# A change to a kernel

A Trainium2 kernel in raw Bass. Each change is traced through the code before it is run; then its result is given, and at the end why.

## The inputs

From the reference program:

~~~python
kernel_name = 'mk_gnn_preln_d4_gnn_r8_9f9e7b'
~~~

The reference program's inputs, by name, type and shape:

~~~text
x: float32 [512, 512]
src: int32 [16384]
dst: int32 [16384]
L0_gnn_Wq: float32 [512, 512]
L0_gnn_bq: float32 [512]
L0_gnn_Wk: float32 [512, 512]
L0_gnn_bk: float32 [512]
L0_gnn_Wv: float32 [512, 512]
L0_gnn_bv: float32 [512]
L0_gnn_Wo: float32 [512, 512]
L0_gnn_bo: float32 [512]
L0_gnn_W1: float32 [512, 1024]
L0_gnn_b1: float32 [1024]
L0_gnn_W2: float32 [1024, 512]
L0_gnn_b2: float32 [512]
L0_gnn_g1: float32 [512]
L0_gnn_be1: float32 [512]
L0_gnn_g2: float32 [512]
L0_gnn_be2: float32 [512]
L1_gnn_wc: float32 [512, 512]
L1_gnn_wn: float32 [512, 512]
L1_gnn_bias: float32 [512]
L2_gnn_gate_W: float32 [512, 4]
L2_gnn_gate_b: float32 [4]
L2_gnn_Wl: float32 [4, 2, 512, 512]
L2_gnn_bl: float32 [4, 2, 512]
L2_gnn_Wr: float32 [4, 2, 512, 512]
L3_gnn_W: float32 [512, 512]
L3_gnn_b: float32 [512]
~~~

## The kernel

This version passes the check below. Parts that the changes do not touch are left out, as marked.

~~~python
from contextlib import ExitStack
import numpy as np
import concourse.bass as bass
from concourse import mybir
from concourse.alu_op_type import AluOpType as ALU
ACT = mybir.ActivationFunctionType
F32 = mybir.dt.float32
F32R = mybir.dt.float32r
F16 = mybir.dt.float16
BF16 = mybir.dt.bfloat16
I32 = mybir.dt.int32
AX_X = mybir.AxisListType.X
P = 128
EPS = 1e-5
TOP_K = 2
def build(nc, d, out):
    N, D = d["x"].shape
    E = d["src"].shape[0]
    NT = N // P
    DT = D // P
    FT = 2 * D // P
    CH = E // P
    HEADS = 8
    HD = D // HEADS
    PAIRS = HEADS // 2
    EXPERTS = d["L2_gnn_gate_W"].shape[1]
    SCALE = float(HD) ** -0.5
    HN = N // 2
    STEPS = 2 * NT
    HALF = N // 2
    DIGIT = 6
    POOL_HEADS = 2
    UN = 8
    UW = 4
    RING = 32
    SEGMENTS = CH // RING
    FAR = 2.0 ** 100
    W_SCALE = 2.0 ** 9
    assert N == D == 512 and NT == DT == 4 and HD == 64 and CH % RING == 0 and RING % UN == 0
    at = [-(-nc.sbuf_base // 32) * 32]
    def region(size):
        start = at[0]
        at[0] += size
        return start
    def place(name, shape, dt, offset):
        return nc.alloc_sbuf_tensor_at(name, shape, dt, offset=offset)
    MAT = NT * D * 4
# ... lines 48 to 68 left out
    VZ = 3 * HD
# ... lines 70 to 104 left out
    def little(name, shape, dt=F32):
        start = small[0]
        size = int(np.prod(shape[1:])) * (2 if dt == BF16 else 4)
        small[0] += -(-size // 32) * 32
        return place(name, shape, dt, start)
# ... lines 110 to 145 left out
    def matrix(a, rows=slice(0, D), cols=slice(0, D)):
        return a[rows, cols].rearrange("(t p) n -> p t n", p=P)
# ... lines 148 to 152 left out
    FIRST_EXPERT = len(units)
# ... lines 154 to 158 left out
    W_LAST = len(units) - 1
# ... lines 160 to 167 left out
    def ln_no(k, t):
        return ln_order.index((k, t)) + 1
    out_order = [(k, t) for k in (LN0, LN3, LN4, LN5) for t in range(NT)]
    def ln_out_no(k, t):
        return out_order.index((k, t)) + 1
    T0, T1, T3, T4, T5 = range(5)
    def tr_no(k, t):
        return NT * k + t + 1
    ctx = ExitStack()
    with ctx:
        ps = ctx.enter_context(nc.psum_tensor("ps", [P, 8, 512], F32))
        def sem(name):
            return ctx.enter_context(nc.semaphore(name))
# ... lines 181 to 219 left out
        score_done, max_done, centred = sem("score_done"), sem("max_done"), sem("centred")
        exp_done, prob_done, p_hi_made, p_lo_made = sem("exp_done"), sem("prob_done"), sem("p_hi_made"), sem("p_lo_made")
        pv_done = sem("pv_done")
        att_hi_made, att_lo_made = sem("att_hi_made"), sem("att_lo_made")
# ... lines 224 to 252 left out
        def k_bank(j):
            return (4, 5, 6, 0)[j]
        def f32(t):
            return t.bitcast(F32)
        SLOT_BANK = (4, 6, 2)
        def slot_bank(i, g):
            return SLOT_BANK[(2 * i + g) % 3]
        def score_of(i, h):
            half = h // 2 % 2
            return ps[:, slot_bank(i, h // 4) + h % 2, half * HN:(half + 1) * HN]
        def group_scores(i, g):
            bank = slot_bank(i, g)
            return ps[:, bank:bank + 2, :].rearrange("p b (w n) -> p w b n", w=2)
        def scores_by_column(bank, banks):
            return ps[:, bank:bank + banks, :].rearrange("p b (w n) -> p n b w", w=2)
        def attended():
            return ps[:, 0:2, :].rearrange("p b (w n) -> p (b w) n", w=2)
        def probabilities(engine, i, heads):
            e = e_two[i % 2][:, heads]
            return engine.tensor_tensor(e, e, rsum[:, i % 2:i % 2 + 1, :].to_broadcast(list(e.shape)), ALU.mult)
# ... lines 273 to 280 left out
            def load_row(i):
                name, slot = rows_in[i]
                if i in row_free:
                    sp.wait_ge(*row_free[i])
                sp.dma_start(row[slot][:], d[name].unsqueeze(0).to_broadcast([P, D])).then_inc(row_in[slot], 16)
            def load_bl(e):
                if e >= 2:
                    sp.wait_ge(own_made, NT * (e - 1))
                sp.dma_start(row_bl[e % 2][:], d["L2_gnn_bl"][e, 1].unsqueeze(0).to_broadcast([P, D]))\
                  .then_inc(bl_in[e % 2], 16)
            def load_columns():
                with nc.allow_non_contiguous_dma("small per-partition vectors"):
                    for dst, src in ((bq, d["L0_gnn_bq"].rearrange("(j p) -> p j", p=P)),
                                     (bk, d["L0_gnn_bk"].rearrange("(j p) -> p j", p=P)),
                                     (b1[:], d["L0_gnn_b1"].rearrange("(j p) -> p j", p=P)),
                                     (gate_w[:], d["L2_gnn_gate_W"].rearrange("(t p) e -> p t e", p=P)),
                                     (gate_b[:], d["L2_gnn_gate_b"].unsqueeze(0).to_broadcast([P, EXPERTS]))):
                        sp.dma_start(dst, src).then_inc(cols_in, 16)
                    for e in range(EXPERTS):
                        sp.dma_start(bl0[:, e, :], d["L2_gnn_bl"][e, 0].rearrange("(j p) -> p j", p=P))\
                           .then_inc(cols_in, 16)
# ... lines 302 to 320 left out
        def _(gp):
# ... lines 322 to 331 left out
            def split_lo(u):
                gp.wait_ge(hi_made, u + 1)
                if u >= 2:
                    gp.wait_ge(*w_spent[u - 2])
                s = u % 2
                gp.tensor_tensor(w_lo[s][:, 0:2], stage[s][:, 0:2], f32(w_hi[s][:, 0:2]), ALU.subtract)
                gp.tensor_tensor(w_lo[s][:, 2:4], stage[s][:, 2:4], f32(w_hi[s][:, 2:4]), ALU.subtract)\
                  .then_inc(lo_made, 1)
            def rstd_of(k):
                for t in range(NT):
                    power(ln_no(k, t))
            def power(n):
                gp.wait_ge(ln_var, n)
                gp.tensor_tensor(rstd[:, n - 1:n], vareps[:, n - 1:n], half_neg, ALU.pow).then_inc(ln_rstd, 1)
            def add_row(i, t, target, done):
                slot = rows_in[i][1]
                if t == 0:
                    gp.wait_ge(row_in[slot], 16 * (1 + sum(s == slot for _, s in rows_in[:i])))
                ins = gp.tensor_tensor(target[:, t, :], target[:, t, :], row[slot][:], ALU.add)
                ins.then_inc(done, 1)
            def split_p_lo(i):
                for g in range(2):
                    gp.wait_ge(p_hi_made, 2 * i + g + 1)
                    if i >= 1:
                        gp.wait_ge(pv_done, 2 * i + g - 1)
                    heads = slice(g * HEADS // 2, (g + 1) * HEADS // 2)
                    gp.tensor_tensor(p_lo[:, heads], e_two[i % 2][:, heads], f32(p_hi[:, heads]),
                                     ALU.subtract).then_inc(p_lo_made, 1)
            rstd_of(LN0)
            split_lo(WQ)
            split_lo(WK)
            gp.wait_ge(tr_done, tr_no(T0, NT - 1))
            for t in range(NT):
                add_row(BO, t, h_sb, bo_added)
            split_lo(WV)
            gp.wait_ge(onehot_used, CH // UN)
            gp.memset(f32(vz_hi[:, :, :, HD:2 * HD]), 0.0).then_inc(vz_zero, 1)
            gp.memset(f32(vz_lo[:, :, :, HD:2 * HD]), 0.0).then_inc(vz_zero, 1)
            split_lo(WO)
            for i in range(STEPS):
                gp.wait_ge(rinv_made, i + 1)
                probabilities(gp, i, slice(HEADS - POOL_HEADS, HEADS)).then_inc(prob_pool, 1)
                split_p_lo(i)
                if i == 1:
                    split_lo(W1A)
            rstd_of(LN1)
            for t in range(NT):
                gp.wait_ge(tr_done, tr_no(T1, t))
                add_row(B2, t, h_sb, b2_added)
            gp.memset(ones[:], 1.0).then_inc(ones_made, 1)
            split_lo(W1B)
            for t in range(NT):
                add_row(BETA2, t, x_sb, be2_added)
            split_lo(W2A)
            split_lo(W2B)
            split_lo(WN)
            for k, t in ln_order[2 * NT:4 * NT]:
                power(ln_no(k, t))
            split_lo(WC)
            for t in range(NT):
                gp.wait_ge(ln_out, ln_out_no(LN3, t))
                add_row(BIAS1, t, x_sb, bias1_added)
            gp.wait_ge(pow_ask, 1)
            gp.tensor_tensor(isd[:], isd[:], half_neg.to_broadcast([P, NT]), ALU.pow).then_inc(pow_made, 1)
            split_lo(FIRST_EXPERT)
            rstd_of(LN4)
            for u in range(FIRST_EXPERT + 1, W_LAST + 1):
                split_lo(u)
            rstd_of(LN5)
        @block.scalar
        def _(act):
            def split_hi(u):
                act.wait_ge(stage_in[u % 2], 16 * (u // 2 + 1))
                if u >= 2:
                    act.wait_ge(*w_spent[u - 2])
                nc.scalar.activation(w_hi[u % 2][:], stage[u % 2][:], ACT.Copy).then_inc(hi_made, 1)
            def normalise(k, t, dst, src, func):
                n = ln_no(k, t)
                act.wait_ge(ln_scale, ln_out_no(k, t))
                nc.scalar.activation(dst[:, t, :], src[:, t, :], func, scale=rstd[:, n - 1:n],
                                     bias=shift[:, n - 1:n]).then_inc(ln_out, 1)
            def transposed_hi(k, bank, only=None):
                for t in range(NT) if only is None else [only]:
                    act.wait_ge(tr_done, tr_no(k, t))
                    nc.scalar.activation(T_hi[:, :, t * P:(t + 1) * P],
                                         ps[:, bank + t, :].rearrange("p (k n) -> p k n", k=DT),
                                         ACT.Copy).then_inc(tr_hi, 1)
            for t in range(NT):
                normalise(LN0, t, h_sb, x_sb, ACT.Relu)
                if t < 2:
                    split_hi(WQ + t)
            transposed_hi(T0, 0)
            act.wait_ge(cols_in, 16 * (5 + EXPERTS))
            for j in range(PAIRS):
                act.wait_ge(q_done, j + 1)
                nc.scalar.activation(q_hi[:, j, :], ps[:, j, :], ACT.Identity, bias=bq[:, j:j + 1])\
                  .then_inc(q_hi_made, 1)
            split_hi(WV)
            for j in range(PAIRS):
                act.wait_ge(k_done, j + 1)
                nc.scalar.activation(k_hi[:, j, :], ps[:, k_bank(j), :], ACT.Identity, bias=bk[:, j:j + 1])\
                  .then_inc(k_hi_made, 1)
            split_hi(WO)
            act.wait_ge(digits_made, 1)
            nc.scalar.activation(ct_hi[:], digits[:], ACT.Copy).then_inc(ct_hi_made, 1)
            for t in range(NT):
                act.wait_ge(v_sum, t + 1)
                nc.scalar.activation(vz_hi[:, t].rearrange("p j (w c) -> p j w c", w=3)[:, :, 0:3:2, :],
                                     tmp[:, t, :].rearrange("p (j w c) -> p j w c", j=PAIRS, w=2), ACT.Copy)\
                  .then_inc(v_hi_made, 1)
            split_hi(W1A)
            def exponentials(i):
                if i == 1:
                    act.wait_ge(v_lo_made, NT)
                if i >= 2:
                    act.wait_ge(p_lo_made, 2 * (i - 1))
                for g in range(2):
                    act.wait_ge(centred, 2 * i + g + 1)
                    heads = e_two[i % 2][:, g * HEADS // 2:(g + 1) * HEADS // 2]
                    nc.scalar.activation(heads.rearrange("p (w b) n -> p w b n", w=2), group_scores(i, g), ACT.Exp,
                                         scale=SCALE).then_inc(exp_done, 1)
            def attended_hi(half):
                act.wait_ge(pv_done, 2 * NT * (half + 1))
                nc.scalar.activation(T_hi[:, :, half * HN:(half + 1) * HN], attended(), ACT.Copy)\
                  .then_inc(att_hi_made, 1)
            exponentials(0)
            for i in range(STEPS):
                if i == NT:
                    attended_hi(0)
                if i + 1 < STEPS:
                    exponentials(i + 1)
                for g in range(2):
                    act.wait_ge(prob_done, 2 * i + g + 1)
                    if g:
                        act.wait_ge(prob_pool, i + 1)
                    if i >= 1:
                        act.wait_ge(pv_done, 2 * i + g - 1)
                    heads = slice(g * HEADS // 2, (g + 1) * HEADS // 2)
                    nc.scalar.activation(p_hi[:, heads], e_two[i % 2][:, heads], ACT.Copy).then_inc(p_hi_made, 1)
            attended_hi(1)
            for t in range(NT):
                act.wait_ge(c_tr, t + 1)
                nc.scalar.activation(c_hi[:, t, :], ps[:, t, :], ACT.Copy).then_inc(c_hi_made, 1)
            split_hi(W1B)
            transposed_hi(T1, 4)
            for j in range(FT):
                if j == DT:
                    split_hi(W2A)
                act.wait_ge(ff_done, j + 1)
                nc.scalar.activation(ff_hi[:, j, :], ps[:, j, :], ACT.Relu, bias=b1[:, j:j + 1])\
                  .then_inc(ff_hi_made, 1)
            split_hi(W2B)
            split_hi(WN)
            for t in range(NT):
                normalise(LN3, t, h_sb, x_sb, ACT.Relu)
                if t >= 1:
                    transposed_hi(T3, 4, t - 1)
            split_hi(WC)
            transposed_hi(T3, 4, NT - 1)
            for t in range(NT):
                act.wait_ge(beta_done, t + 1)
                nc.scalar.activation(R_hi[:, t, :], ps[:, t, :], ACT.Copy).then_inc(beta_hi_made, 1)
            split_hi(FIRST_EXPERT)
            split_hi(FIRST_EXPERT + 1)
            act.wait_ge(gamma_done, NT)
            for t in range(NT):
                normalise(LN4, t, h_sb, x_sb, ACT.Relu)
                act.wait_ge(ln_out, ln_out_no(LN4, t))
                nc.scalar.activation(R_hi[:, t, :], h_sb[:, t, :], ACT.Copy).then_inc(hr_hi_made, 1)
                if t >= 1:
                    transposed_hi(T4, 0, t - 1)
            transposed_hi(T4, 0, NT - 1)
            for j in range(DT):
                act.wait_ge(agg_sum, j + 1)
                nc.scalar.activation(agg_hi[:, j, :], tmp[:, j, :], ACT.Copy).then_inc(agg_hi_made, 1)
            act.wait_ge(gexp_ask, 1)
            nc.scalar.activation(gate[:], logit[:], ACT.Exp).then_inc(gexp_done, 1)
            for e in range(EXPERTS):
                u = FIRST_EXPERT + 4 * e
                split_hi(u + 2)
                for j in range(DT):
                    act.wait_ge(hid_done, DT * e + j + 1)
                    nc.scalar.activation(hid_hi[:, j, :], ps[:, j, :], ACT.Relu, bias=bl0[:, e, j:j + 1])\
                      .then_inc(hid_hi_made, 1)
                split_hi(u + 3)
                for t in range(NT):
                    act.wait_ge(z_done, NT * e + t + 1)
                    nc.scalar.activation(z_hi[:, t, :], ps[:, 4 + t, :], ACT.Copy).then_inc(z_hi_made, 1)
                split_hi(u + 4)
                if e < EXPERTS - 1:
                    split_hi(u + 5)
                for t in range(NT):
                    act.wait_ge(expert_sum, NT * e + t + 1)
                    nc.scalar.activation(part[:, t, :], part[:, t, :], ACT.Relu, scale=gate[:, t, e:e + 1])\
                      .then_inc(expert_out, 1)
            for t in range(NT):
                normalise(LN5, t, h_sb, x_sb, ACT.Relu)
                if t >= 1:
                    transposed_hi(T5, 0, t - 1)
            transposed_hi(T5, 0, NT - 1)
            for t in range(NT):
                act.wait_ge(H_made, t + 1)
                nc.scalar.activation(R_hi[:, t, :], tmp[:, t, :], ACT.Copy).then_inc(H_hi_made, 1)
            for t in range(NT):
                act.wait_ge(last_sum, t + 1)
                nc.scalar.activation(tmp[:, t, :], tmp[:, t, :], ACT.Relu, scale=isd[:, t:t + 1])\
                  .then_inc(last_relu, 1)
        @block.vector
        def _(v):
            order = [0]
            def link(ins):
                order[0] += 1
                ins.then_inc(dve, 1)
                v.wait_ge(dve, order[0])
            def norm_stats(k, t, src):
                n = ln_no(k, t)
                link(nc.vector.bn_stats(stats[:], src[:, t, :]))
                link(nc.vector.bn_aggr(moments[:, n - 1, :], stats[:]))
                nc.vector.tensor_scalar(vareps[:, n - 1:n], moments[:, n - 1, 1:2], EPS, None, ALU.add)\
                  .then_inc(ln_var, 1)
            def norm_shift(k, t):
                n = ln_no(k, t)
                v.wait_ge(ln_rstd, n)
                nc.vector.scalar_tensor_tensor(shift[:, n - 1:n], moments[:, n - 1, 0:1], -1.0, rstd[:, n - 1:n],
                                               ALU.mult, ALU.mult).then_inc(ln_scale, 1)
            def norm_scaled(k, t, gain):
                n = ln_no(k, t)
                v.wait_ge(ln_rstd, n)
                link(nc.vector.tensor_scalar(h_sb[:, t, :], h_sb[:, t, :], moments[:, n - 1, 0:1], rstd[:, n - 1:n],
                                             ALU.subtract, ALU.mult))
                link(nc.vector.tensor_tensor(h_sb[:, t, :], h_sb[:, t, :], gain[:], ALU.mult))
            def wait_row(i):
                slot = rows_in[i][1]
                v.wait_ge(row_in[slot], 16 * (1 + sum(s == slot for _, s in rows_in[:i])))
                return row[slot]
            def transposed_lo(k, bank, t):
                v.wait_ge(tr_hi, tr_no(k, t))
                cols = slice(t * P, (t + 1) * P)
                nc.vector.tensor_tensor(T_lo[:, :, cols], ps[:, bank + t, :].rearrange("p (k n) -> p k n", k=DT),
                                        f32(T_hi[:, :, cols]), ALU.subtract).then_inc(tr_lo, 1)
            for t in range(NT):
                v.wait_ge(x_in[t], 16)
                norm_stats(LN0, t, x_sb)
                if t >= 1:
                    norm_shift(LN0, t - 1)
# ... lines 577 to 590 left out
                        v.wait_ge(onehot_used, g + (first - RING) // UN + 1)
                    for s in range(UN):
                        c = g * UN + (first + s)
                        slot = g * UN + (first % RING + s)
                        nc.vector.tensor_scalar(one_dst[:, bass.ds(slot, 1), :].squeeze(1), iota_n[:, 0:HALF],
                                                edge_m[:, 1, bass.ds(c, 1)], None, ALU.is_equal)
                        last = nc.vector.tensor_scalar(one_src[:, bass.ds(slot, 1), :].squeeze(1), iota_n[:, 0:HALF],
                                                       edge_m[:, 0, bass.ds(c, 1)], edge_w[:, bass.ds(c, 1)],
                                                       ALU.is_equal, ALU.mult)
                    last.then_inc(onehot, 1)
            packed_one_hots(0, RING // 2)
            for t in range(NT):
                transposed_lo(T0, 0, t)
            packed_one_hots(RING // 2, RING // 2)
            packed_one_hots(RING, RING)
            v.wait_ge(cols_in, 16 * (5 + EXPERTS))
            for j in range(PAIRS):
                v.wait_ge(q_hi_made, j + 1)
                nc.vector.scalar_tensor_tensor(q_lo[:, j, :], ps[:, j, :], bq[:, j:j + 1], f32(q_hi[:, j, :]),
                                               ALU.add, ALU.subtract).then_inc(q_lo_made, 1)
            packed_one_hots(2 * RING, RING)
            for j in range(PAIRS):
                v.wait_ge(k_hi_made, j + 1)
                nc.vector.scalar_tensor_tensor(k_lo[:, j, :], ps[:, k_bank(j), :], bk[:, j:j + 1],
                                               f32(k_hi[:, j, :]), ALU.add, ALU.subtract).then_inc(k_lo_made, 1)
            packed_one_hots(3 * RING, RING)
            v.wait_ge(onehot_used, CH // UN)
            link(nc.vector.tensor_scalar(packed[:], ps[:, 7, :].rearrange("p (m n) -> p m n", m=2), W_SCALE, 2.0 ** 24,
                                         ALU.mult, ALU.min))
            for src_up in range(2):
                for dst_up in range(2):
                    shift_by = DIGIT * (dst_up + 2 * src_up)
                    last = nc.vector.tensor_scalar(
                        digits[:, 2 * dst_up:2 * dst_up + 2, src_up * HALF:(src_up + 1) * HALF], packed[:], shift_by,
                        2 ** DIGIT - 1 if shift_by < 3 * DIGIT else 2 ** 24 - 1, ALU.logical_shift_right,
                        ALU.bitwise_and)
            last.then_inc(digits_made, 1)
            v.wait_ge(digits_made, 1)
            link(nc.vector.tensor_reduce(in_deg[:], digits[:], AX_X, ALU.add))
            link(nc.vector.tensor_reduce(checked[:, 0:1], in_deg[:], AX_X, ALU.add))
            link(nc.vector.tensor_reduce(checked[:, 1:2], ps[:, 7, :], AX_X, ALU.max))
            link(nc.vector.tensor_scalar(checked[:, 1:2], checked[:, 1:2], 2.0 ** 24 / W_SCALE, -(2.0 ** 24), ALU.is_ge,
                                         ALU.mult))
            nc.vector.tensor_tensor(checked[:, 0:1], checked[:, 0:1], checked[:, 1:2], ALU.add).then_inc(total_ask, 1)
            nc.vector.tensor_scalar(no_edge[:], digits[:], 0.0, FAR, ALU.is_equal, ALU.mult)
            v.wait_ge(total_done, 1)
            nc.vector.tensor_scalar(slow_flag[0:1, :], ps[0:1, 7, 0:1], float(E), None, ALU.not_equal)\
              .then_inc(flag_made, 1)
            v.wait_ge(flag_made, 1)
            slow = v.value_load(slow_flag[0:1, 0:1], min_val=0, max_val=1)
            v.wait_ge(ct_hi_made, 1)
            with v.If(slow > 0):
                def whole_one_hots(s, c):
                    nc.vector.tensor_scalar(all_dst[:, s, :], iota_n[:], edge_f[:, 1, bass.ds(c, 1)], None,
                                            ALU.is_equal)
                    nc.vector.tensor_scalar(all_src[:, s, :], iota_n[:], edge_f[:, 0, bass.ds(c, 1)], None,
                                            ALU.is_equal).then_inc(all_onehot, 1)
                for s in range(UW):
                    whole_one_hots(s, s)
                with v.Fori(1, CH // UW) as g:
                    for s in range(UW):
                        v.wait_ge(all_used, g * UW + (s + 1 - UW))
                        whole_one_hots(s, g * UW + s)
                v.wait_ge(all_used, CH)
                nc.vector.tensor_copy(ct_hi[:], ps[:, 4:8, :]).then_inc(all_copied, 1)
                v.wait_ge(all_copied, 1)
                nc.vector.tensor_tensor(ct_lo[:], ps[:, 4:8, :], f32(ct_hi[:]), ALU.subtract)
                nc.vector.tensor_reduce(in_deg[:], ps[:, 4:8, :], AX_X, ALU.add)
                nc.vector.tensor_scalar(no_edge[:], ps[:, 4:8, :], 0.0, FAR, ALU.is_equal, ALU.mult)\
                  .then_inc(all_copied, 1)
                v.wait_ge(all_copied, 2)
            link(nc.vector.tensor_scalar(inv_in[:], in_deg[:], 1.0, None, ALU.max))
            nc.vector.reciprocal(inv_in[:], inv_in[:]).then_inc(ct_ready, 1)
            bv_row = wait_row(BV)
            for t in range(NT):
                v.wait_ge(v_done, t + 1)
                nc.vector.tensor_tensor(tmp[:, t, :], ps[:, t, :], bv_row[:], ALU.add).then_inc(v_sum, 1)
            def maxima(i):
                v.wait_ge(score_done, i + 1)
                if i >= 1:
                    v.wait_ge(centred, 2 * i)
                low, high = sorted(slot_bank(i, g) for g in range(2))
                if high == low + 2:
                    nc.vector.tensor_reduce(m_bf[:], scores_by_column(low, 4), mybir.AxisListType.XY, ALU.max)\
                      .then_inc(max_done, 1)
                else:
                    nc.vector.tensor_reduce(m_half[:, 0], scores_by_column(low, 2), mybir.AxisListType.XY, ALU.max)
                    link(nc.vector.tensor_reduce(m_half[:, 1], scores_by_column(high, 2), mybir.AxisListType.XY,
                                                 ALU.max))
                    nc.vector.tensor_tensor(m_bf[:], m_half[:, 0], m_half[:, 1], ALU.max).then_inc(max_done, 1)
            def attended_lo(half):
                cols = slice(half * HN, (half + 1) * HN)
                v.wait_ge(att_hi_made, half + 1)
                nc.vector.tensor_tensor(T_lo[:, :, cols], attended(), f32(T_hi[:, :, cols]),
                                        ALU.subtract).then_inc(att_lo_made, 1)
            maxima(0)
            for t in range(NT):
                v.wait_ge(v_hi_made, t + 1)
                hi, lo = (vz[:, t].rearrange("p j (w c) -> p j w c", w=3)[:, :, 0:3:2, :] for vz in (vz_hi, vz_lo))
                nc.vector.tensor_tensor(lo, tmp[:, t, :].rearrange("p (j w c) -> p j w c", j=PAIRS, w=2), f32(hi),
                                        ALU.subtract).then_inc(v_lo_made, 1)
            for i in range(STEPS):
                e = e_two[i % 2]
                if i + 1 < STEPS:
                    maxima(i + 1)
                if i == NT:
                    attended_lo(0)
                v.wait_ge(exp_done, 2 * (i + 1))
                r = rsum[:, i % 2, :]
                if i >= 2:
                    v.wait_ge(prob_done, 2 * (i - 1))
                    v.wait_ge(prob_pool, i - 1)
                link(nc.vector.tensor_reduce(r, e[:].rearrange("p h n -> p n h"), AX_X, ALU.add))
                nc.vector.reciprocal(r, r).then_inc(rinv_made, 1)
                v.wait_ge(rinv_made, i + 1)
                probabilities(nc.vector, i, slice(0, HEADS // 2)).then_inc(prob_done, 1)
                probabilities(nc.vector, i, slice(HEADS // 2, HEADS - POOL_HEADS)).then_inc(prob_done, 1)
            g1_row, be1_row = wait_row(GAMMA1), wait_row(BETA1)
            def h1_start(t):
                v.wait_ge(wo_done, t + 1)
                v.wait_ge(bo_added, t + 1)
                link(nc.vector.tensor_tensor(h_sb[:, t, :], ps[:, 4 + t, :], h_sb[:, t, :], ALU.add))
                norm_stats(LN1, t, h_sb)
            def h1_finish(t):
                norm_scaled(LN1, t, g1_row)
                nc.vector.tensor_tensor(h_sb[:, t, :], h_sb[:, t, :], be1_row[:], ALU.add).then_inc(h_ready, 1)
            h1_start(0)
            h1_start(1)
            attended_lo(1)
            h1_finish(0)
            h1_start(2)
            h1_finish(1)
            h1_start(3)
            h1_finish(2)
            transposed_lo(T1, 4, 0)
            h1_finish(3)
            for t in range(1, NT):
                transposed_lo(T1, 4, t)
            v.wait_ge(c_hi_made, NT)
            link(nc.vector.tensor_reduce(out_deg[:], f32(c_hi[:]), AX_X, ALU.add))
            for j in range(DT):
                v.wait_ge(ff_hi_made, j + 1)
                link(nc.vector.tensor_scalar(tmp[:, j, :], ps[:, j, :], b1[:, j:j + 1], 0.0, ALU.add, ALU.max))
                nc.vector.tensor_tensor(ff_lo[:, j, :], tmp[:, j, :], f32(ff_hi[:, j, :]),
                                        ALU.subtract).then_inc(ff_lo_made, 1)
            v.wait_ge(ff_lo_made, DT)
            for j in range(DT, FT):
                v.wait_ge(ff_hi_made, j + 1)
                link(nc.vector.tensor_scalar(tmp[:, j - DT, :], ps[:, j, :], b1[:, j:j + 1], 0.0, ALU.add, ALU.max))
                nc.vector.tensor_tensor(ff_lo[:, j, :], tmp[:, j - DT, :], f32(ff_hi[:, j, :]),
                                        ALU.subtract).then_inc(ff_lo_made, 1)
            with v.If(slow > 0):
                v.wait_ge(c_lo_tr, NT)
                nc.vector.tensor_copy(c_lo[:], ps[:, 4:8, :]).then_inc(c_lo_made, 1)
                v.wait_ge(c_lo_made, 1)
                nc.vector.tensor_reduce(inv_out[:], f32(c_lo[:]), AX_X, ALU.add).then_inc(c_lo_made, 1)
                v.wait_ge(c_lo_made, 2)
                nc.vector.tensor_tensor(out_deg[:], out_deg[:], inv_out[:], ALU.add).then_inc(c_lo_made, 1)
                v.wait_ge(c_lo_made, 3)
            link(nc.vector.reciprocal(no_edge_nan[:], out_deg[:]))
            link(nc.vector.tensor_scalar(no_edge_nan[:], no_edge_nan[:], 0.0, None, ALU.mult))
            link(nc.vector.tensor_scalar(out_deg[:], out_deg[:], 1.0, None, ALU.max))
            link(nc.vector.reciprocal(inv_out[:], out_deg[:]))
            nc.vector.tensor_scalar(isd[:], in_deg[:], 1.0, None, ALU.add).then_inc(pow_ask, 1)
            v.wait_ge(ff_lo_made, FT)
            for t in range(NT):
                nc.vector.tensor_scalar(tmp[:, t, 0:P], ident[:], inv_in[:, t:t + 1], None, ALU.mult)\
                  .then_inc(diag_made, 1)
            v.wait_ge(deg_done, 1)
            nc.vector.tensor_copy(inv_in_row[:], ps[:, 4, :]).then_inc(deg_made, 1)
            g2_row = wait_row(GAMMA2)
            def x1_finish(t):
                norm_scaled(LN2, t, g2_row)
                v.wait_ge(be2_added, t + 1)
                link(nc.vector.tensor_tensor(x_sb[:, t, :], x_sb[:, t, :], h_sb[:, t, :], ALU.add))
                norm_stats(LN3, t, x_sb)
            for t in range(NT):
                v.wait_ge(w2_done, t + 1)
                v.wait_ge(b2_added, t + 1)
                ins = nc.vector.tensor_tensor(h_sb[:, t, :], ps[:, t, :], h_sb[:, t, :], ALU.add)
                ins.then_inc(y2_read, 1)
                v.wait_ge(y2_read, t + 1)
                norm_stats(LN2, t, h_sb)
                if t >= 2:
                    norm_shift(LN3, t - 2)
                if t >= 1:
                    x1_finish(t - 1)
            norm_shift(LN3, NT - 2)
            transposed_lo(T3, 4, 0)
            x1_finish(NT - 1)
            norm_shift(LN3, NT - 1)
            for t in range(1, NT):
                transposed_lo(T3, 4, t)
            for t in range(NT):
                v.wait_ge(beta_hi_made, t + 1)
                nc.vector.tensor_tensor(R_lo[:, t, :], ps[:, t, :], f32(R_hi[:, t, :]), ALU.subtract)\
                  .then_inc(beta_lo_made, 1)
            v.wait_ge(cols_in, 16 * (5 + EXPERTS))
            link(nc.vector.tensor_copy(gw_hi[:], gate_w[:]))
            nc.vector.tensor_tensor(gw_lo[:], gate_w[:], f32(gw_hi[:]), ALU.subtract).then_inc(gate_split, 1)
            for t in range(NT):
                v.wait_ge(alpha_done, t + 1)
                v.wait_ge(bias1_added, t + 1)
                nc.vector.tensor_tensor(x_sb[:, t, :], ps[:, 4 + t, :], x_sb[:, t, :], ALU.add)\
                  .then_inc(alpha_added, 1)
            v.wait_ge(alpha_added, NT)
            def row_lo(t):
                v.wait_ge(hr_hi_made, t + 1)
                nc.vector.tensor_tensor(R_lo[:, t, :], h_sb[:, t, :], f32(R_hi[:, t, :]), ALU.subtract)\
                  .then_inc(hr_lo_made, 1)
            for t in range(NT + 3):
# ... lines 802 to 820 left out
            def over_experts(a):
                return a[:].unsqueeze(2).to_broadcast([P, NT, EXPERTS])
# ... lines 823 to 865 left out
                def add_expert(t):
                    v.wait_ge(expert_out, NT * e + t + 1)
                    ins = nc.vector.tensor_tensor(x_sb[:, t, :], x_sb[:, t, :], part[:, t, :], ALU.add)
                    ins.then_inc(x3_made, 1)
                    if e == EXPERTS - 1:
                        v.wait_ge(x3_made, NT * e + t + 1)
                        norm_stats(LN5, t, x_sb)
# ... lines 873 to 896 left out
            def finish(t):
                v.wait_ge(last_relu, t + 1)
                nc.vector.scalar_tensor_tensor(x_sb[:, t, :], tmp[:, t, :], no_edge_nan[:, t:t + 1], x_sb[:, t, :],
                                               ALU.add, ALU.add).then_inc(x4_made, 1)
# ... lines 901 to 907 left out
        def _(pe):
            def mm3(goal, a_hi, a_lo, b_hi, b_lo, start, stop, **kw):
                nc.tensor.matmul(goal, a_hi, b_hi, start=start, stop=False, **kw)
                nc.tensor.matmul(goal, a_hi, b_lo, start=False, stop=False, **kw)
                return nc.tensor.matmul(goal, a_lo, b_hi, start=False, stop=stop, **kw)
            def weights(u):
                pe.wait_ge(lo_made, u + 1)
                return w_hi[u % 2], w_lo[u % 2]
            def col(t):
                return slice(t * P, (t + 1) * P)
            def transposes(bank, t):
                for j in range(DT):
                    last = nc.tensor.transpose(ps[:, bank + t, col(j)], h_sb[:, t, col(j)], ident[:])
                last.then_inc(tr_done, 1)
            def rows_tile(bank, t, w, done):
                for k in range(DT):
                    last = mm3(ps[:, bank + t, :], T_hi[:, k, col(t)], T_lo[:, k, col(t)], w[0][:, k, :],
                               w[1][:, k, :], k == 0, k == DT - 1)
                last.then_inc(done, 1)
# ... lines 927 to 943 left out
            def count_segment(n):
                with pe.Fori(0, RING // UN) as g:
                    pe.wait_ge(onehot, g + (n * (RING // UN) + 1))
                    for s in range(UN):
                        rows = one_src[:, bass.ds(g * UN + s, 1), :].squeeze(1)
                        for m in range(2):
                            cols = one_dst[:, bass.ds(g * UN + s, 1), m * P:(m + 1) * P].squeeze(1)
                            last = nc.tensor.matmul(ps[:, 7, m * HALF:(m + 1) * HALF], cols, rows,
                                                    start=False, stop=False, skip_group_check=True)
                    last.then_inc(onehot_used, 1)
            for t in range(NT):
                pe.wait_ge(ln_out, ln_out_no(LN0, t))
                pe.wait_ge(consts, 4)
                transposes(0, t)
            pe.wait_ge(zero_made, 1)
            nc.tensor.matmul(ps[:, 7, :], zeros[:, 0:P], zeros[:], start=True, stop=False, skip_group_check=True)
            pe.wait_ge(tr_lo, tr_no(T0, NT - 1))
            hi, lo = weights(WQ)
            for j in range(DT):
                for k in range(DT):
                    last = mm3(ps[:, j, :], hi[:, k, col(j)], lo[:, k, col(j)], T_hi[:, k, :], T_lo[:, k, :],
                               k == 0, k == DT - 1)
                last.then_inc(q_done, 1)
            count_segment(0)
            hi, lo = weights(WK)
            for j in range(DT):
                if k_bank(j) == 0:
                    pe.wait_ge(q_lo_made, 1)
                for k in range(DT):
                    last = mm3(ps[:, k_bank(j), :], hi[:, k, col(j)], lo[:, k, col(j)], T_hi[:, k, :], T_lo[:, k, :],
                               k == 0, k == DT - 1)
                last.then_inc(k_done, 1)
            count_segment(1)
            count_segment(2)
            count_segment(3)
            pe.wait_ge(k_lo_made, PAIRS)
            pe.wait_ge(q_lo_made, PAIRS)
            w = weights(WV)
            for t in range(NT):
                rows_tile(0, t, w, v_done)
            pe.wait_ge(total_ask, 1)
            nc.tensor.matmul(ps[0:1, 7, 0:1], checked[:, 0:1], one_col, start=True, stop=True).then_inc(total_done, 1)
            pe.wait_ge(flag_made, 1)
            slow = pe.value_load(slow_flag[0:1, 0:1], min_val=0, max_val=1)
            with pe.If(slow > 0):
                def count(slot, value, start):
                    pe.wait_ge(all_onehot, value)
                    for t in range(NT):
                        last = nc.tensor.matmul(ps[:, 4 + t, :], all_dst[:, slot, col(t)], all_src[:, slot, :],
                                                start=start, stop=False, skip_group_check=True)
                    last.then_inc(all_used, 1)
                for s in range(UW):
                    count(s, s + 1, s == 0)
                with pe.Fori(1, CH // UW) as g:
                    for s in range(UW):
                        count(s, g * UW + (s + 1), False)
                pe.wait_ge(all_copied, 2)
            def twice(a):
                return a.unsqueeze(1).to_broadcast([P, 2, HN])
            def scores(i, g):
                mt, half, n = i % NT, i // NT, 2 * i + g
                if n == 0:
                    pe.wait_ge(neg_made, 1)
                    pe.wait_ge(ct_ready, 1)
                elif n == 2:
                    pe.wait_ge(v_sum, NT)
                elif n > 2:
                    pe.wait_ge(exp_done, n - 2)
                q = slice(half * HN, (half + 1) * HN)
                for b in range(2):
                    nc.tensor.matmul(ps[:, slot_bank(i, g) + b, :], neg_ident[:], twice(no_edge[:, mt, q]),
                                     start=True, stop=False, skip_group_check=True)
                for h in range(4 * g, 4 * g + 4):
                    rows, j = slice(HD * (h % 2), HD * (h % 2 + 1)), h // 2
                    last = mm3(score_of(i, h), k_hi[rows, j, col(mt)], k_lo[rows, j, col(mt)], q_hi[rows, j, q],
                               q_lo[rows, j, q], False, False, skip_group_check=True)
                if g:
                    last.then_inc(score_done, 1)
            def centre(i, g):
                pe.wait_ge(max_done, i + 1)
                for b in range(2):
                    last = nc.tensor.matmul(ps[:, slot_bank(i, g) + b, :], neg_ident[:], twice(m_bf[:]), start=False,
                                            stop=True, skip_group_check=True)
                last.then_inc(centred, 1)
            def values(i, part_no):
                mt = i % NT
                if i == 0:
                    pe.wait_ge(v_lo_made, NT)
                    pe.wait_ge(vz_zero, 2)
                if i == NT:
                    pe.wait_ge(att_lo_made, 1)
                pe.wait_ge(p_lo_made, 2 * i + part_no + 1)
                for h in range(4 * part_no, 4 * part_no + 4):
                    cols = slice(HD * (h % 2), HD * (h % 2) + P)
                    goal = ps[:, h // 4, (h // 2 % 2) * HN:(h // 2 % 2 + 1) * HN]
                    last = mm3(goal, vz_hi[:, mt, h // 2, cols], vz_lo[:, mt, h // 2, cols], p_hi[:, h, :],
                               p_lo[:, h, :], mt == 0 and h % 4 == 0, mt == NT - 1 and h % 4 == 3,
                               skip_group_check=True)
                last.then_inc(pv_done, 1)
            scores(0, 0)
            scores(0, 1)
            scores(1, 0)
            for i in range(STEPS):
                centre(i, 0)
                centre(i, 1)
                if i + 1 < STEPS:
                    scores(i + 1, 1)
                if i + 2 < STEPS:
                    scores(i + 2, 0)
                if i >= 1:
                    values(i - 1, 0)
                    values(i - 1, 1)
            pe.wait_ge(exp_done, 2 * STEPS)
            w = weights(WO)
            for t in range(NT // 2):
                rows_tile(4, t, w, wo_done)
            values(STEPS - 1, 0)
            values(STEPS - 1, 1)
            pe.wait_ge(att_lo_made, 2)
            for t in range(NT // 2, NT):
                rows_tile(4, t, w, wo_done)
            def count_transposes(src, bank, done):
                for s in range(NT):
                    for t in range(NT):
                        last = nc.tensor.transpose(ps[:, bank + s, col(t)], f32(src[:, t, col(s)]), ident[:])
                    last.then_inc(done, 1)
            count_transposes(ct_hi, 0, c_tr)
            for t in range(NT):
                pe.wait_ge(h_ready, t + 1)
                transposes(4, t)
            for j in range(DT):
                pe.wait_ge(c_hi_made, j + 1)
            hi, lo = weights(W1A)
            for half in range(2):
                pe.wait_ge(tr_lo, tr_no(T1, 2 * half + 1))
                n = slice(half * HN, (half + 1) * HN)
                for j in range(DT):
                    for k in range(DT):
                        last = mm3(ps[:, j, n], hi[:, k, col(j)], lo[:, k, col(j)], T_hi[:, k, n], T_lo[:, k, n],
                                   half == 0 and k == 0, k == DT - 1, skip_group_check=True)
                    if half:
                        last.then_inc(ff_done, 1)
            hi, lo = weights(W1B)
            for j in range(DT, FT):
                for k in range(DT):
                    last = mm3(ps[:, j, :], hi[:, k, col(j - DT)], lo[:, k, col(j - DT)],
                               T_hi[:, k, :], T_lo[:, k, :], k == 0, k == DT - 1)
                last.then_inc(ff_done, 1)
            for half in range(2):
                hi, lo = weights(W2A + half)
                pe.wait_ge(ff_lo_made, DT * (half + 1))
                for t in range(NT):
                    for k in range(DT):
                        f = half * DT + k
                        last = mm3(ps[:, t, :], ff_hi[:, f, col(t)], ff_lo[:, f, col(t)], hi[:, k, :],
                                   lo[:, k, :], f == 0, f == FT - 1)
                    last.then_inc(w2_done if half else w2_half_done, 1)
                if half == 0:
                    with pe.If(slow > 0):
                        pe.wait_ge(ff_lo_made, FT)
                        count_transposes(ct_lo, 4, c_lo_tr)
                        pe.wait_ge(c_lo_made, 1)
                    pe.wait_ge(diag_made, NT)
                    pe.wait_ge(ones_made, 1)
                    for t in range(NT):
                        last = nc.tensor.matmul(ps[:, 4, col(t)], ones[:], tmp[:, t, 0:P], start=True, stop=True)
                    last.then_inc(deg_done, 1)
            pe.wait_ge(deg_made, 1)
            w = weights(WN)
            for t in range(NT):
                pe.wait_ge(ln_out, ln_out_no(LN3, t))
                transposes(4, t)
                if t >= 1:
                    pe.wait_ge(tr_lo, tr_no(T3, t - 1))
                    pe.wait_ge(y2_read, t)
                    rows_tile(0, t - 1, w, beta_done)
            pe.wait_ge(tr_lo, tr_no(T3, NT - 1))
            pe.wait_ge(y2_read, NT)
            rows_tile(0, NT - 1, w, beta_done)
            w = weights(WC)
            for t in range(NT):
                rows_tile(4, t, w, alpha_done)
            pe.wait_ge(beta_lo_made, NT)
            sums_over_edges(0, ct_hi, ct_lo, R_hi, R_lo, beta_lo_made, 0, gamma_done)
            pe.wait_ge(alpha_added, NT)
            for k in range(NT):
                pe.wait_ge(ln_out, ln_out_no(LN4, k))
                transposes(0, k)
                pe.wait_ge(hr_lo_made, k + 1)
                for j in range(DT):
                    goal = ps[:, 4 + j, :]
                    nc.tensor.matmul(goal, R_hi[:, k, col(j)], c_hi[:, k, :], start=k == 0, stop=False)
                    last = nc.tensor.matmul(goal, R_lo[:, k, col(j)], c_hi[:, k, :], start=False, stop=k == NT - 1)
                    if k == NT - 1:
                        last.then_inc(agg_done, 1)
                if k == NT - 2:
                    with pe.If(slow > 0):
                        for j in range(DT):
                            for kk in range(NT - 1):
                                nc.tensor.matmul(ps[:, 4 + j, :], R_hi[:, kk, col(j)], c_lo[:, kk, :],
                                                 start=False, stop=False, skip_group_check=True)
                        pe.wait_ge(hr_lo_made, NT)
                        for j in range(DT):
                            nc.tensor.matmul(ps[:, 4 + j, :], R_hi[:, NT - 1, col(j)], c_lo[:, NT - 1, :],
                                             start=False, stop=False, skip_group_check=True)
            pe.wait_ge(tr_lo, tr_no(T4, NT - 1))
            pe.wait_ge(gate_split, 1)
            for t in range(NT):
                for k in range(DT):
                    last = mm3(ps[:, 3, t * EXPERTS:(t + 1) * EXPERTS], T_hi[:, k, col(t)], T_lo[:, k, col(t)],
                               gw_hi[:, k, :], gw_lo[:, k, :], k == 0, k == DT - 1)
            last.then_inc(logits_done, 1)
            for e in range(EXPERTS):
                for n, (a_hi, a_lo) in enumerate(((T_hi, T_lo), (agg_hi, agg_lo))):
                    hi, lo = weights(FIRST_EXPERT + 4 * e + n)
                    if n == 0 and e >= 1:
                        pe.wait_ge(own_made, NT * e)
# ... lines 1161 to 1199 left out
_INS = ["x", "src", "dst",
# ... lines 1201 to 1204 left out
def kernel(**inputs):
# ... lines 1206 to 1209 left out
    for name in _INS:
        a = np.ascontiguousarray(inputs[name])
        arrays[f"in_{name}"] = a
        d[name] = nc.dram_tensor(f"in_{name}", a.shape, mybir.dt.from_np(a.dtype), kind="ExternalInput").ap()
    out = nc.dram_tensor("out", arrays["in_x"].shape, F32, kind="ExternalOutput").ap()
# ... lines 1215 to 1218 left out
~~~

## The check

Each version is built for the chip and then run in the instruction-level simulator with its race detector on. The run must end, and the outputs must be finite and agree with the reference within bounds. A version can fail by a data race, a semaphore race, a deadlock, NaN or inf, wrong values, a read of memory that it has not written, or a refusal by the build. The simulator fills memory that was never written with NaN and refuses most reads of bytes that still belong to an earlier tile.

## Change 1, to the kernel above

~~~diff
--- before.py
+++ after.py
@@ -443,9 +443,9 @@
             def exponentials(i):
                 if i == 1:
                     act.wait_ge(v_lo_made, NT)
-                if i >= 2:
-                    act.wait_ge(p_lo_made, 2 * (i - 1))
                 for g in range(2):
+                    if i >= 2:
+                        act.wait_ge(p_lo_made, 2 * i + g - 3)
                     act.wait_ge(centred, 2 * i + g + 1)
                     heads = e_two[i % 2][:, g * HEADS // 2:(g + 1) * HEADS // 2]
                     nc.scalar.activation(heads.rearrange("p (w b) n -> p w b n", w=2), group_scores(i, g), ACT.Exp,
@@ -1046,13 +1046,16 @@
             for i in range(STEPS):
                 centre(i, 0)
                 centre(i, 1)
+                if i >= 2:
+                    values(i - 2, 0)
                 if i + 1 < STEPS:
                     scores(i + 1, 1)
+                if i >= 2:
+                    values(i - 2, 1)
                 if i + 2 < STEPS:
                     scores(i + 2, 0)
-                if i >= 1:
-                    values(i - 1, 0)
-                    values(i - 1, 1)
+            values(STEPS - 2, 0)
+            values(STEPS - 2, 1)
             pe.wait_ge(exp_done, 2 * STEPS)
             w = weights(WO)
             for t in range(NT // 2):
~~~

### Trace

1. Hunk by hunk.
- ACT, `exponentials(i)`: the wait on `p_lo_made` moves into the `g` loop. Its value goes from `2 * (i - 1)` to `2 * i + g - 3`, guarding writes of `e_two[i % 2]`, four heads per `g`.
- PE, step loop: `values` for step i-1 at the end of trip i becomes `values(i - 2, 0)` before `scores(i + 1, 1)` and `values(i - 2, 1)` after it. Banks 0 and 1, `pv_done`.
- PE, after the loop: `values(STEPS - 2, 0)` and `(…, 1)` are added before the `exp_done` wait.

2. Values of the ACT wait. i=2 gives 1 and 2; i=4 gives 5 and 6; i=7 gives 11 and 12. `split_p_lo(i)` increments once per group, so group g of step i-2 is count 2(i-2)+g+1 = 2i+g-3. The counts match.

3. Can `Exp` for group 0 overwrite heads 0..3 that are still read? Readers of step i-2 are the DVE reduce, the DVE probabilities, the ACT `p_hi` and the Pool `p_lo`. The chain is reduce, `rinv_made`, `prob_done`, `p_hi_made`, `p_lo_made`, each carried by a semaphore. Pool's probabilities touch heads 6..7, which belong to group 1, and `p_hi` of group 1 waits `prob_pool`. Group 1's `Exp` waits for the second count. Ordered on both halves.

4. Coverage of `values`. Trips 2..7 run steps 0..5, the added lines run step 6, and the existing `values(STEPS - 1, …)` run step 7. Each step is run once and in order, so `pv_done` still counts 2i+g+1. Banks 0,1 do not meet `SLOT_BANK` pairs 4-5, 6-7, 2-3.

5. First trips: does the later `values` starve ACT? ACT trip 1 issues `exponentials(2)` (`p_lo_made` 1 and 2, `centred` 5 and 6), then `p_hi` with `pv_done` 1 and 2. `values(0, 0)` comes in PE trip 2 after `centre(2, …)`, which needs `max_done` 3, which needs `scores(2, 1)` from PE trip 1. That has n=5 and waits `exp_done` 3, supplied by `exponentials(1)` in ACT trip 0. `values(0, 1)` follows `scores(3, 1)`, n=7, `exp_done` 5, which is `exponentials(2)` group 0, ahead of the `p_hi` that waits. No cycle there.

6. Trip 3 in the same manner. ACT issues `exponentials(4)`, bringing `exp_done` to 10, then `p_hi(3)` waits `pv_done` 5 and 6. PE trip 4 gives 5 from `values(2, 0)`; `scores(5, 1)`, n=11, waits `exp_done` 9, met; then `values(2, 1)` gives 6. `scores(6, 0)`, n=12, waits 10, met. Pool finishes `p_lo(3)`, so `p_lo_made` reaches 8.

7. ACT trip i=4 begins with `if i == NT: attended_hi(0)`, before `exponentials(i + 1)`. That runs `act.wait_ge(pv_done, 2 * NT * (half + 1))`, value 8, which only `values(3, 1)` supplies. Where does PE issue it now? In trip 5.

8. PE trip 5: `centre(5, …)` needs `max_done` 6. DVE trip 4 runs `maxima(5)` before `attended_lo(0)`; its `score_done` 6 and `centred` 10 are available, so centre passes. `values(3, 0)` passes with `p_lo_made` 7 and brings `pv_done` to 7. Next is `scores(6, 1)`: n = 2*6+1 = 13, and `pe.wait_ge(exp_done, n - 2)` asks for 11.

9. Is 11 reachable? `exponentials(0)` to `exponentials(4)` give 10. The eleventh is `exponentials(5)` group 0, which ACT issues after `attended_hi(0)`. ACT stands at `pv_done` >= 8 with the value 7; PE stands at `exp_done` >= 11 with the value 10. `values(3, 1)` is behind PE's wait and `exponentials(5)` is behind ACT's wait. The Trainium skill's PSUM page calls ScalarE's queue strict FIFO, and its TensorE page keeps MATMULs in program order; a stalled wait therefore holds what follows it in each stream.

10. Can another engine break it? DVE waits `att_hi_made` 1 in `attended_lo(0)`, which comes from the stuck ACT. Pool waits `rinv_made` 5, which comes from DVE after that. `exp_done` is incremented only by ACT's `Exp` and `pv_done` only by PE's `values` in the printed code. In the old order `values(3, 1)` followed `scores(6, 0)`, asking only 10, so the cycle is new.

11. Remaining place: the added tail `values(6, …)` is never reached. Weighing: the halved wait and bank use close cleanly; the ACT and PE cycle at `pv_done` 8 against `exp_done` 11 holds on every schedule. The forecast is a hang midway through attention, before any output is compared.

Verdict before the run: it deadlocks (chance of passing: 2 in 100).

### Result

The version deadlocked.

~~~text
DeadlockException: Deadlock detected!
simulate(): machine quiescent with 43 timeline(s) still parked — deadlock:
  core 0 I-178: parked on SemWait { wait: SyncWait { sync_type: semaphore, id: 137, ant_name: Some("h_ready"), wait_mode: sem_ge_imm, wait_value: Some(4), wait_reg: None }, receive_overhead_ns: 0 }
  core 0 I-2274: parked on SemWait { wait: SyncWait { sync_type: semaphore, id: 163, ant_name: Some("att_hi_made"), wait_mode: sem_ge_imm, wait_value: Some(1), wait_reg: None }, receive_overhead_ns: 7 }
  core 0 I-316: parked on SemWait { wait: SyncWait { sync_type: semaphore, id: 129, ant_name: Some("rinv_made"), wait_mode: sem_ge_imm, wait_value: Some(5), wait_reg: None }, receive_overhead_ns: 35 }
  core 0 I-4195: parked on SemWait { wait: SyncWait { sync_type: semaphore, id: 158, ant_name: Some("exp_done"), wait_mode: sem_ge_imm, wait_value: Some(11), wait_reg: None }, receive_overhead_ns: 29 }
[cut]
~~~

## Trying a fix

Steps 7 to 9 found it: `exp_done` 11 is PE's wait, `att_hi_made` 1 DVE's, `rinv_made` 5 Pool's; ACT's `pv_done` line is likely cut. Putting `exponentials(5)` before `attended_hi(0)` supplies 11 and keeps the change's interleaving; regrouping `values` on PE would undo it.

~~~diff
--- before.py
+++ after.py
@@ -457,8 +457,8 @@
             exponentials(0)
             for i in range(STEPS):
+                if i + 1 < STEPS:
+                    exponentials(i + 1)
                 if i == NT:
                     attended_hi(0)
-                if i + 1 < STEPS:
-                    exponentials(i + 1)
                 for g in range(2):
                     act.wait_ge(prob_done, 2 * i + g + 1)
~~~

`exponentials(5)` needs `p_lo_made` 7 and 8 and `centred` 11 and 12, all available without `attended_hi(0)`, since `maxima(5)` precedes `attended_lo(0)`. Then `scores(6, 1)` runs, `values(3, 1)` brings `pv_done` to 8, and ACT and DVE release each other. Banks 0 and 1 stay protected because `values(4, 0)` waits `att_lo_made` 1. A later cycle is the new risk, but trips 6 and 7 and the tail close by count; left-out lines keep some doubt. Chance of passing: 90 in 100.

The patched version passed the check.

The run confirms that the wait cycle is gone and that the moved ACT waits and the new `values` order pass the check; the patched version was not run on a chip. The swap cures the fault and keeps the whole change, but issues `attended_hi(0)` behind `exponentials(5)`. By reading, `values(i - 2, 1)` ahead of `scores(i + 1, 1)` would also break the cycle, but would give up the change's interleaving.

## Why change 1 failed

The rule is that an engine's wait holds everything behind it in its stream, so two engines must not each wait for what stands behind the other's wait. It rests on the code's waits and the Trainium skill's PSUM page, where ScalarE's queue is strict FIFO and matmuls run in program order. Before the change, `values(3, 1)` ran a trip earlier, after `scores(6, 0)`, whose wait for `exp_done` 10 ACT meets before `attended_hi(0)`. A chip would hang too (not run).

The trace in hindsight. Steps 7 to 9 decided the case and hold; the printed messages show PE's wait for `exp_done` 11 and the stalls of DVE and Pool that step 10 foresaw. ACT's own wait is not among the printed lines, but DVE's wait for `att_hi_made` 1 shows that `attended_hi(0)` had not finished. Recounted, `2 * i + g - 3` gives 1 and 2 at i = 2 and 11 and 12 at i = 7, as step 2 says. The patched version keeps that moved wait and passed, which supports step 3's closing in the simulator. No second fault showed, and the cycle rests on printed lines alone.

To carry over. When work moves behind another wait in one engine's stream, recheck each wait on other engines for that work's count, and see whether what meets the new wait stands behind one of them, directly or through further engines.
